# A change to a kernel

A Trainium2 kernel in raw Bass. Each change is traced through the code before it is run; then its result is given, and at the end why.

## The inputs

From the reference program:

~~~python
kernel_name = 'mk_adj_resnorm_d2_adj_r2_864c64'
~~~

The reference program's inputs, by name, type and shape:

~~~text
x: float32 [16, 512, 128]
adj: float32 [16, 512, 512]
L1_gnn_w_se: float32 [3, 128]
L1_gnn_b_se: float32 [3]
L1_gnn_conv1_w: float32 [128, 128, 1]
L1_gnn_bn1_g: float32 [128]
L1_gnn_bn1_b: float32 [128]
L1_gnn_bn1_m: float32 [128]
L1_gnn_bn1_v: float32 [128]
L1_gnn_conv2_w: float32 [128, 128, 17]
L1_gnn_bn2_g: float32 [128]
L1_gnn_bn2_b: float32 [128]
L1_gnn_bn2_m: float32 [128]
L1_gnn_bn2_v: float32 [128]
L1_gnn_w_msg: float32 [128, 128]
L1_gnn_b_msg: float32 [128]
L1_gnn_w_ih: float32 [384, 256]
L1_gnn_b_ih: float32 [384]
L1_gnn_w_hh: float32 [384, 128]
L1_gnn_b_hh: float32 [384]
~~~

## The kernel

This version passes the check below. Parts that the changes do not touch are left out, as marked.

~~~python
from contextlib import ExitStack
import numpy as np
import concourse.bass as bass
from concourse import mybir
F32 = mybir.dt.float32
F32R = mybir.dt.float32r
ALU = mybir.AluOpType
ACT = mybir.ActivationFunctionType
AX = mybir.AxisListType
B, N, D = 16, 512, 128
T = N // 128
SE = 3
TAPS = 17
PAD = TAPS // 2
HT = (TAPS + 1) // 2
HALF = N // 2
HW = HALF + PAD
EPS = 1e-5
MIN_NORM = 1e-15
MAX_NORM = 1.0 - 0.004
ARTANH_MAX = float(np.float32(1 - 1e-07))
WAVES = [0, 1, 4, B]
AHEAD = 4
AHEAD_SUMS = [(4, 8, 8, 6), (3, 7, 8, 4)]
AHEAD_ROOTS = [(0, 12), (12, 26), (26, 36), (36, 48)]
SERIES_BELOW = 0.25
SERIES = [1.0 / (2 * k + 1) for k in range(8)]
(V_G1, V_B1, V_M1, V_V1, V_G2, V_B2, V_M2, V_V2, V_IR, V_IZ, V_IN, V_HR, V_HZ, V_HN, V_SE) = range(15)
N_VEC = 15
# ... lines 30 to 46 left out
def build(nc, x, adj_t, w_conv2, w_gru, w_small, vectors, b_msg, rows_const, ident_in, out):
    with ExitStack() as ctx:
        def sem(name):
            return ctx.enter_context(nc.semaphore(name))
        def sb(name, shape, dt=F32, where=ctx):
            return where.enter_context(nc.sbuf_tensor(name, shape, dt))
        def psum(name):
            return ctx.enter_context(nc.psum_tensor(name, [128, 512], F32))
# ... lines 55 to 62 left out
        conv_hi = sb("conv_hi", [128, 3, HT, 128], F32R)
# ... lines 64 to 91 left out
        x1t = [sb(f"x1t{i}", [128, N]) for i in range(2)]
# ... lines 93 to 110 left out
        filt = sb("filt", [128, 2, HT, 128], where=prep)
# ... lines 112 to 137 left out
        nn = sb("nn", [128, N])
        xd = sb("xd", [128, N])
        o = sb("o", [128, N])
        y2 = sb("y2", [128, T, 128])
# ... lines 142 to 159 left out
        S = {n: sem(n) for n in names}
        def at(b, per, k):
            return b * per + k
        xr_dram = x.rearrange("b (t p) d -> b p t d", p=128)
        adj_dram = adj_t.rearrange("b (t p) i -> b p t i", p=128)
        out_dram = out.rearrange("b (t p) d -> b p t d", p=128)
        def row_of(dram, b):
            return dram[b] if isinstance(b, int) else dram[bass.ds(b, 1)].rearrange("a p t d -> (a p) t d")
        block = ctx.enter_context(nc.Block())
        @block.sync
        def _(sp):
            def load_x(b, par):
                sp.dma_start(x_rows[par][:], row_of(xr_dram, b)).then_inc(S[f"x_in{par}"], 16)
            def load_adj(b, par):
                sp.dma_start(adj_sb[par][:], row_of(adj_dram, b)).then_inc(S[f"adj_in{par}"], 16)
            def load(n, par):
                sp.wait_ge(S["y1_done"], at(n - 2, T, T))
                load_x(n, par)
                sp.wait_ge(S["am_done"], at(n - 2, T, T))
                load_adj(n, par)
            def load_ahead(c):
                b0 = WAVES[2] + AHEAD * c
                sp.dma_start(x_ahead[c % 2][:], x[b0:b0 + AHEAD].rearrange("b (t p) d -> p (b t) d", p=128)
                             ).then_inc(S[f"x_ahead{c % 2}"], 16)
            def store(b, par):
                sp.wait_ge(S["out_done"], at(b, T, T))
                sp.dma_start(row_of(out_dram, b), y_out[par][:]).then_inc(S[f"stored{par}"], 16)
            load_x(0, 0)
            sp.dma_start(vec[:], vectors).then_inc(S["prep_vec"], 16)
            sp.dma_start(rows[:], rows_const).then_inc(S["prep_rows"], 16)
            load_adj(0, 0)
            load_x(1, 1)
            for i in range(2):
                sp.dma_start(x_early[i][:], row_of(xr_dram, 2 + i)).then_inc(S[f"x_early{i}"], 16)
            sp.dma_start(w2_st[:], w_conv2).then_inc(S["prep_w2"], 16)
            sp.dma_start(small_st[:], w_small).then_inc(S["prep_small"], 16)
            sp.dma_start(ident[:], ident_in).then_inc(S["prep_ident"], 16)
            sp.dma_start(gru_st[:], w_gru).then_inc(S["prep_gru"], 16)
            sp.dma_start(bmsg[:], b_msg.rearrange("(a c d) -> a c d", a=1, c=1).to_broadcast([128, T, 128])
                         ).then_inc(S["prep_bmsg"], 16)
            load_adj(1, 1)
            load_ahead(0)
            load_ahead(1)
            sp.wait_ge(S["sum_sq_done"], (WAVES[2] + AHEAD) * T)
            load_ahead(2)
            load(2, 0)
            with sp.Fori(3, B - 1, 2) as n:
                load(n, 1)
                store(n - 3, 0)
                load(n + 1, 0)
                store(n - 2, 1)
            load(B - 1, 1)
            for b in range(B - 4, B):
                store(b, b % 2)
            for par in range(2):
                sp.wait_ge(S[f"stored{par}"], 16 * (B // 2))
        @block.gpsimd
        def _(pool):
# ... lines 218 to 223 left out
            def roots(k0, k1):
                pool.wait_ge(S["sum_sq_done"], k1)
                pool.tensor_tensor(root[:, k0:k1], sum_sq[:, k0:k1], pow_half[:, k0:k1], ALU.pow
                                   ).then_inc(S["root_done"], 1)
            def roots_ahead(part):
                roots(WAVES[2] * T + AHEAD_ROOTS[part][0], WAVES[2] * T + AHEAD_ROOTS[part][1])
            def front_xt(n, par, loaded):
                pool.wait_ge(S[f"x_in{par}"], loaded)
                if isinstance(n, int):
                    pool.wait_ge(S["art_done"], 1 + (n >= WAVES[1]) + (n >= WAVES[2]))
                if not (isinstance(n, int) and n == 0):
                    pool.wait_ge(S["supp_mm"], n)
                a = art[:, n * T:(n + 1) * T] if isinstance(n, int) else art[:, bass.ds(n * T, T)]
                pool.tensor_tensor(xt[:], x_rows[par][:], a.unsqueeze(2).to_broadcast([128, T, 128]), ALU.mult
                                   ).then_inc(S["xt_done"], 1)
            def main_hsum(b):
                pool.wait_ge(S["h_done"], b + 1)
                pool.tensor_tensor(h[:, 2, :], h[:, 0, :], h[:, 1, :], ALU.add).then_inc(S["hsum_done"], 1)
                pool.tensor_tensor(h_hi[:, 2, :], h[:, 0, :], h[:, 1, :], ALU.add).then_inc(S["shi_done"], 1)
                pool.wait_ge(S["hsum_done"], b + 1)
                pool.wait_ge(S["shi_done"], b + 1)
                pool.tensor_tensor(h_lo[:, 2, :], h[:, 2, :], h_hi[:, 2, :].bitcast(F32), ALU.subtract
                                   ).then_inc(S["slo_done"], 1)
            def front_pow_norm(n):
                pool.wait_ge(S["ss_done"], at(n, T, T))
                pool.tensor_tensor(norm0[:], ss[:], pow_half[:, 0:T], ALU.pow).then_inc(S["pow_ns"], 1)
            def front_pow_rstd(n):
                pool.wait_ge(S["ve1_done"], n + 1)
                pool.tensor_tensor(rstd1[:], ve1[:], neg_half_pow[:], ALU.pow).then_inc(S["pow_v1"], 1)
            def tail_xd(t, par):
                pool.wait_ge(S["nn_done"], t + 1)
                pool.tensor_tensor(xd[:], x1t[par][:], nn[:], ALU.subtract).then_inc(S["xd_done"], 1)
            def tail_pow(t):
                pool.wait_ge(S["ve2_done"], t + 1)
                pool.tensor_tensor(rstd2[:], ve2[:], neg_half_pow[:], ALU.pow).then_inc(S["pow_v2"], 1)
            def step(b, par, first=False, front=True, loaded=None, early=None, late=None):
                n, t = b + 1, b - 1
                if front:
                    front_xt(n, 1 - par, loaded)
                if not first:
                    tail_xd(t, 1 - par)
                main_hsum(b)
                if early is not None:
                    roots_ahead(early)
                if front:
                    front_pow_norm(n)
                    front_pow_rstd(n)
                if late is not None:
                    roots_ahead(late)
                if not first:
                    tail_pow(t)
            roots(0, WAVES[1] * T)
            front_xt(0, 0, 16)
            roots(WAVES[1] * T, WAVES[2] * T)
            front_pow_norm(0)
            front_pow_rstd(0)
            step(0, 0, first=True, loaded=16, late=0)
            step(1, 1, loaded=32, early=1, late=2)
            step(2, 0, loaded=32, early=3)
            with pool.Fori(3, B - 1, 2) as b:
                step(b, 1, loaded=8 * b + 24)
                step(b + 1, 0, loaded=8 * b + 24)
            step(B - 1, 1, front=False)
            tail_xd(B - 1, 1)
            tail_pow(B - 1)
        @block.scalar
        def _(act):
            def sum_squares(dst, src, b0, tiles):
                for k in tiles:
                    act.activation(dst[:, k, :], src[:, k, :], ACT.Square, accum_out=sum_sq[:, b0 * T + k:b0 * T + k + 1]
                                   ).then_inc(S["sum_sq_done"], 1)
            def squares_ahead(step, point):
                k0 = sum(AHEAD_SUMS[0]) * step + sum(AHEAD_SUMS[step][:point])
                for k in range(k0, k0 + AHEAD_SUMS[step][point]):
                    c, k_in = divmod(k, AHEAD * T)
                    if k_in == 0:
                        act.wait_ge(S[f"x_ahead{c % 2}"], 16 * (c // 2 + 1))
                    sum_squares(x_ahead[c % 2], x_ahead[c % 2], WAVES[2] + AHEAD * c, (k_in,))
            def logs(wave):
                act.wait_ge(S["ln_ready"], wave + 1)
                c = slice(WAVES[wave] * T, WAVES[wave + 1] * T)
                act.activation(log[:, c], log_arg[:, c], ACT.Ln).then_inc(S["ln_done"], 1)
            def tanh_table():
                act.activation(table_in[:], pow_half[:, 0:1], ACT.Tanh)
            def front_support(n):
                act.wait_ge(S["supp_mm"], n + 1)
                act.activation(supp[:], bank_p[:], ACT.Copy).then_inc(S["supp_out"], 1)
            def front_squares(n):
                act.wait_ge(S["srow_mm"], n + 1)
                for t in range(T):
                    act.activation(supp_sq[:, t, :], bank_x[:, t * 128:(t + 1) * 128], ACT.Square,
                                   accum_out=ss[:, t:t + 1]).then_inc(S["ss_done"], 1)
            def front_tanh(n):
                act.wait_ge(S["norm_done"], n + 1)
                act.activation(th[:], norm[:], ACT.Tanh).then_inc(S["th_done"], 1)
            def front_x1(n, par):
                if not (isinstance(n, int) and n < 2):
                    act.wait_ge(S["y2_done"], n - 1)
                act.wait_ge(S["nb1_done"], n + 1)
                for t in range(T):
                    act.activation(x1_rows[par][:, t, :], y1[:, t, :], ACT.Identity, bias=nbias1[:, t:t + 1],
                                   scale=rstd1[:, t:t + 1]).then_inc(S["x1_done"], 1)
            def front_x1t(n, par):
                act.wait_ge(S["x1t_mm"], n + 1)
                act.activation(x1t_hi[par][:], bank_x[:], ACT.Copy)
                act.activation(x1t[par][:], bank_x[:], ACT.Copy).then_inc(S["x1t_out"], 1)
                act.activation(x1_bias[:], bank_x[:], ACT.Identity, bias=der[:, W_BI2:W_BI2 + 1]
                               ).then_inc(S["x1t_out"], 1)
            def tail_rz(t):
                act.wait_ge(S["r_mm"], t + 1)
                act.activation(tr[:], bank_a[0][:], ACT.Tanh, bias=der[:, W_HR:W_HR + 1], scale=0.5
                               ).then_inc(S["tr_done"], 1)
                act.wait_ge(S["z_mm"], t + 1)
                act.activation(tz[:], bank_a[1][:], ACT.Tanh, bias=der[:, W_HZ:W_HZ + 1], scale=0.5
                               ).then_inc(S["tz_done"], 1)
            def tail_n(t):
                act.wait_ge(S["npre_done"], t + 1)
                act.activation(nn[:], un[:], ACT.Tanh, bias=vec[:, V_IN:V_IN + 1]).then_inc(S["nn_done"], 1)
            def main_h(b):
                act.wait_ge(S["conv1_done"], b + 1)
                for buf, done in ((h, "h_done"), (h_hi, "hhi_done")):
                    act.activation(buf[:, 0:2, PAD // 2:PAD // 2 + HALF], bank_x[:].rearrange("p (m g) -> p g m", g=2),
                                   ACT.Relu, bias=der[:, W_BI1:W_BI1 + 1], scale=der[:, W_SC1:W_SC1 + 1]
                                   ).then_inc(S[done], 1)
            def main_mix(b):
                act.wait_ge(S["se_done"], b + 1)
                act.activation(s_mix[:], bank_y[:], ACT.Identity, bias=der[:, W_NU:W_NU + 1],
                               scale=rows[:, C_MU:C_MU + 1]).then_inc(S["smix_done"], 1)
            def main_ghn(b):
                act.wait_ge(S["ghn_mm"], b + 1)
                act.activation(ghn[:], bank_v[:], ACT.Identity, bias=der[:, W_HHN:W_HHN + 1], scale=0.5
                               ).then_inc(S["ghn_done"], 1)
            def main_msg(b):
                act.wait_ge(S["msgv_done"], b + 1)
                act.activation(msg_hi[:], msg[:], ACT.Relu).then_inc(S["msg_hi_done"], 1)
            def main_tab(b):
                act.wait_ge(S["q_done"], b + 1)
                act.activation(q_hi[:], q[:], ACT.Copy).then_inc(S["qhi_done"], 1)
                act.activation(ta[:], q[:], ACT.Identity, bias=rows[:, C_BA:C_BA + 1], scale=rows[:, C_AA:C_AA + 1]
                               ).then_inc(S["tatb_done"], 1)
                act.activation(tb[:], q[:], ACT.Identity, bias=rows[:, C_BB:C_BB + 1], scale=rows[:, C_AB:C_AB + 1]
                               ).then_inc(S["tatb_done"], 1)
            def main_exp(b, t):
                act.wait_ge(S["dist_mm"], at(b, T, t + 1))
                act.activation(e[:, t, :], bank_a[t % 2][:], ACT.Exp, scale=2.0).then_inc(S["exp_done"], 1)
            def main_amhi(b, t):
                act.wait_ge(S["am_done"], at(b, T, t + 1))
                act.activation(am_hi[:, t, :], e[:, t, :], ACT.Copy).then_inc(S["amhi_done"], 1)
            def main_conv_hi(b):
                act.wait_ge(S["cv_done"], b + 1)
                act.activation(xc_hi[:], cv[:], ACT.Relu).then_inc(S["xc_hi_done"], 1)
            def main_nm_hi(b):
                act.wait_ge(S["nmp_mm"], b + 1)
                act.activation(nm_hi[:], bank_y[:], ACT.Copy).then_inc(S["nm_hi_done"], 1)
            def tail_out(t, par, stored):
                act.wait_ge(S["nb2_done"], t + 1)
                if stored is not None:
                    act.wait_ge(S[f"stored{par}"], stored)
                for k in range(T):
                    act.activation(y_out[par][:, k, :], y2[:, k, :], ACT.Identity, bias=nbias2[:, k:k + 1],
                                   scale=rstd2[:, k:k + 1]).then_inc(S["out_done"], 1)
            def step(b, par, front=True, stored=None):
                n, t = b + 1, b - 1
                early = isinstance(b, int) and b < len(AHEAD_SUMS)
                with_logs = isinstance(b, int) and b == len(AHEAD_SUMS)
                if not (isinstance(b, int) and b < 1):
                    tail_rz(t)
                main_h(b)
                main_mix(b)
                if not (isinstance(b, int) and b < 1):
                    tail_n(t)
                main_tab(b)
                main_msg(b)
                main_ghn(b)
                if front:
                    front_support(n)
                if not (isinstance(b, int) and b < 2):
                    tail_out(b - 2, par, stored)
                if early:
                    squares_ahead(b, 0)
                main_exp(b, 0)
                main_exp(b, 1)
                if front:
                    front_squares(n)
                main_amhi(b, 0)
                main_amhi(b, 1)
                main_exp(b, 2)
                main_exp(b, 3)
                if front:
                    front_tanh(n)
                if early:
                    squares_ahead(b, 1)
                main_amhi(b, 2)
                main_amhi(b, 3)
                if early:
                    squares_ahead(b, 2)
                if with_logs:
                    logs(2)
                    tanh_table()
                if front:
                    front_x1(n, 1 - par)
                main_conv_hi(b)
                main_nm_hi(b)
                if front:
                    front_x1t(n, 1 - par)
                if early:
                    squares_ahead(b, 3)
            act.wait_ge(S["x_in0"], 16)
            sum_squares(x_sq[0], x_rows[0], 0, range(T))
            logs(0)
            act.wait_ge(S["x_in1"], 16)
            sum_squares(x_sq[1], x_rows[1], 1, range(T))
            for i in range(2):
                act.wait_ge(S[f"x_early{i}"], 16)
                sum_squares(x_early[i], x_early[i], 2 + i, range(T))
            act.wait_ge(S["prep_small"], 16)
            act.activation(small_hi[:], small_st[:], ACT.Copy).then_inc(S["small_hi_done"], 1)
            act.wait_ge(S["prep_w2"], 16)
            act.activation(conv_hi[:, 0, :, :], w2_st[:, 0:TAPS:2, :], ACT.Copy).then_inc(S["conv_hi_done"], 1)
            act.wait_ge(S["filt_done"], 1)
            act.activation(conv_hi[:, 1:3, :, :], filt[:], ACT.Copy).then_inc(S["conv_hi_done"], 1)
            logs(1)
            tanh_table()
            front_support(0)
            front_squares(0)
            front_tanh(0)
            act.wait_ge(S["prep_gru"], 16)
            act.activation(gru_hi[:], gru_st[:], ACT.Copy).then_inc(S["gru_hi_done"], 1)
            front_x1(0, 0)
            act.wait_ge(S["vec_done"], 1)
            front_x1t(0, 0)
            step(0, 0)
            step(1, 1)
            step(2, 0)
            step(3, 1)
            step(4, 0, stored=16)
            with act.Fori(5, B - 1, 2) as b:
                step(b, 1, stored=8 * b - 24)
                step(b + 1, 0, stored=8 * b - 8)
            step(B - 1, 1, front=False, stored=8 * (B - 1) - 24)
            tail_rz(B - 1)
            tail_out(B - 2, 0, 8 * (B - 1) - 8)
            tail_n(B - 1)
            tail_out(B - 1, 1, 8 * (B + 1) - 24)
        @block.vector
        def _(dve):
            steps = [0]
            def small(ins):
                steps[0] += 1
                ins.then_inc(S["small_step"], 1)
                dve.wait_ge(S["small_step"], steps[0])
            for buf in (h, h_hi, h_lo):
                v = buf[:] if buf is h else buf[:].bitcast(F32)
                dve.memset(v[:, :, 0:PAD // 2], 0.0)
                dve.memset(v[:, :, PAD // 2 + HALF:HW], 0.0).then_inc(S["pad_done"], 1)
            dve.wait_ge(S["prep_vec"], 16)
            dve.wait_ge(S["prep_rows"], 16)
            dve.tensor_scalar(der[:, W_T1:W_T1 + 1], vec[:, V_V1:V_V1 + 1], EPS, None, ALU.add).then_inc(S["vec_eps"], 1)
            dve.tensor_scalar(der[:, W_T2:W_T2 + 1], vec[:, V_V2:V_V2 + 1], EPS, None, ALU.add).then_inc(S["vec_eps"], 1)
            def series_of(wave):
                c = slice(WAVES[wave] * T, WAVES[wave + 1] * T)
                dve.wait_ge(S["sum_sq_done"], WAVES[wave + 1] * T)
                small(dve.tensor_scalar(inside[:, c], sum_sq[:, c], 1.0, None, ALU.min))
                small(dve.tensor_scalar(series[:, c], inside[:, c], SERIES[-1], None, ALU.mult))
                for k in SERIES[-2:0:-1]:
                    small(dve.scalar_tensor_tensor(series[:, c], series[:, c], k, inside[:, c], ALU.add, ALU.mult))
                small(dve.tensor_scalar(series[:, c], series[:, c], SERIES[0], None, ALU.add))
            def log_in(wave, roots):
                c = slice(WAVES[wave] * T, WAVES[wave + 1] * T)
                dve.wait_ge(S["root_done"], roots)
                small(dve.tensor_scalar(clipped[:, c], root[:, c], MIN_NORM, None, ALU.max))
                small(dve.tensor_scalar(inside[:, c], clipped[:, c], ARTANH_MAX, None, ALU.min))
                small(dve.tensor_scalar(recip[:, c], inside[:, c], -1.0, 1.0, ALU.mult, ALU.add))
                small(dve.reciprocal(recip[:, c], recip[:, c]))
                dve.scalar_tensor_tensor(log_arg[:, c], inside[:, c], 1.0, recip[:, c], ALU.add, ALU.mult
                                         ).then_inc(S["ln_ready"], 1)
                dve.tensor_scalar(small_n[:, c], inside[:, c], SERIES_BELOW, None, ALU.is_lt)
                small(dve.reciprocal(clipped[:, c], clipped[:, c]))
            def art_out(wave):
                c = slice(WAVES[wave] * T, WAVES[wave + 1] * T)
                dve.wait_ge(S["ln_done"], wave + 1)
                small(dve.scalar_tensor_tensor(log[:, c], log[:, c], 0.5, clipped[:, c], ALU.mult, ALU.mult))
                small(dve.tensor_tensor(series[:, c], series[:, c], log[:, c], ALU.subtract))
                small(dve.tensor_tensor(series[:, c], series[:, c], small_n[:, c], ALU.mult))
                dve.tensor_tensor(art[:, c], log[:, c], series[:, c], ALU.add).then_inc(S["art_done"], 1)
            def channel_vectors():
                small(dve.tensor_tensor(der[:, W_HR:W_HR + 2], vec[:, V_IR:V_IR + 2], vec[:, V_HR:V_HR + 2], ALU.add))
                small(dve.tensor_scalar(der[:, W_HR:W_HR + 2], der[:, W_HR:W_HR + 2], 0.5, None, ALU.mult))
                small(dve.tensor_scalar(der[:, W_HHN:W_HHN + 1], vec[:, V_HN:V_HN + 1], 0.5, None, ALU.mult))
                small(dve.tensor_tensor(der[:, W_NU:W_NU + 1], vec[:, V_SE:V_SE + 1], rows[:, C_MU:C_MU + 1], ALU.mult))
                small(dve.tensor_tensor(der[:, W_NU:W_NU + 1], der[:, W_NU:W_NU + 1], rows[:, C_NU:C_NU + 1], ALU.add))
                dve.wait_ge(S["vec_pow"], 1)
                for k, (g, bb, m, sc, bi) in enumerate(((V_G1, V_B1, V_M1, W_SC1, W_BI1),
                                                        (V_G2, V_B2, V_M2, W_SC2, W_BI2))):
                    small(dve.tensor_tensor(der[:, sc:sc + 1], vec[:, g:g + 1], der[:, W_T3 + k:W_T3 + k + 1], ALU.mult))
                    small(dve.tensor_tensor(der[:, bi:bi + 1], vec[:, m:m + 1], der[:, sc:sc + 1], ALU.mult))
                    ins = dve.tensor_tensor(der[:, bi:bi + 1], vec[:, bb:bb + 1], der[:, bi:bi + 1], ALU.subtract)
                ins.then_inc(S["vec_done"], 1)
            def filters():
                dve.wait_ge(S["prep_w2"], 16)
                even = w2_st[:, 0:TAPS:2, :]
                odd = w2_st[:, 1:TAPS:2, :]
                dve.tensor_tensor(filt[:, 0, 0:HT - 1, :], odd, even[:, 0:HT - 1, :], ALU.subtract)
                dve.tensor_scalar(filt[:, 0, HT - 1, :], even[:, HT - 1, :], -1.0, None, ALU.mult)
                dve.tensor_tensor(filt[:, 1, 1:HT, :], odd, even[:, 1:HT, :], ALU.subtract)
                dve.tensor_scalar(filt[:, 1, 0, :], even[:, 0, :], -1.0, None, ALU.mult).then_inc(S["filt_done"], 1)
            def conv_low(g, part, src):
                dve.wait_ge(S["conv_hi_done"], part)
                dve.tensor_tensor(conv_lo[:, g, :, :], src, conv_hi[:, g, :, :].bitcast(F32), ALU.subtract
                                  ).then_inc(S["conv_lo_done"], 1)
            def front_factor(n):
                dve.wait_ge(S["pow_ns"], n + 1)
                dve.tensor_scalar(norm[:], norm0[:], MIN_NORM, None, ALU.max).then_inc(S["norm_done"], 1)
                dve.wait_ge(S["norm_done"], n + 1)
                dve.reciprocal(rnorm[:], norm[:]).then_inc(S["rnorm_done"], 1)
                dve.wait_ge(S["rnorm_done"], n + 1)
                dve.wait_ge(S["th_done"], n + 1)
                dve.scalar_tensor_tensor(fac[:], th[:], MAX_NORM, rnorm[:], ALU.min, ALU.mult).then_inc(S["fac_done"], 1)
            def front_y1(n, par):
                dve.wait_ge(S["fac_done"], n + 1)
                for t in range(T):
                    dve.scalar_tensor_tensor(y1[:, t, :], bank_x[:, t * 128:(t + 1) * 128], fac[:, t:t + 1],
                                             x_rows[par][:, t, :], ALU.mult, ALU.add).then_inc(S["y1_done"], 1)
            def stats(y, st, mv, ve, b, y_sem, y_per, st_sem, mv_sem, ve_sem):
                for t in range(T):
                    dve.wait_ge(S[y_sem], at(b, y_per, min(t + 1, y_per)))
                    dve.bn_stats(st[:, t, :], y[:, t, :]).then_inc(S[st_sem], 1)
                dve.wait_ge(S[st_sem], at(b, T, T))
                dve.tensor_tensor(mv[:, 0, :], st[:, :, 1], st[:, :, 4], ALU.add)
                dve.tensor_tensor(mv[:, 1, :], st[:, :, 1], st[:, :, 4], ALU.subtract)
                dve.tensor_tensor(mv[:, 2, :], st[:, :, 2], st[:, :, 5], ALU.add).then_inc(S[mv_sem], 1)
                dve.wait_ge(S[mv_sem], at(b, 2, 1))
                dve.tensor_scalar(mv[:, 0, :], mv[:, 0, :], 0.5, None, ALU.mult)
                dve.scalar_tensor_tensor(mv[:, 1, :], mv[:, 1, :], 0.25, mv[:, 1, :], ALU.mult, ALU.mult)
                dve.tensor_scalar(mv[:, 2, :], mv[:, 2, :], 1.0 / D, EPS, ALU.mult, ALU.add).then_inc(S[mv_sem], 1)
                dve.wait_ge(S[mv_sem], at(b, 2, 2))
                dve.tensor_tensor(ve[:], mv[:, 1, :], mv[:, 2, :], ALU.add).then_inc(S[ve_sem], 1)
            def front_bias(n):
                dve.wait_ge(S["pow_v1"], n + 1)
                dve.scalar_tensor_tensor(nbias1[:], mv1[:, 0, :], -1.0, rstd1[:], ALU.mult, ALU.mult
                                         ).then_inc(S["nb1_done"], 1)
            def front_x1lo(n, par):
                dve.wait_ge(S["x1t_out"], at(n, 2, 1))
                dve.tensor_tensor(x1t_lo[par][:], x1t[par][:], x1t_hi[par][:].bitcast(F32), ALU.subtract
                                  ).then_inc(S["x1t_lo_done"], 1)
            def tail_un(t):
                dve.wait_ge(S["tr_done"], t + 1)
                dve.wait_ge(S["ghn_done"], t + 1)
                dve.scalar_tensor_tensor(un[:], tr[:], 1.0, ghn[:], ALU.add, ALU.mult).then_inc(S["un_done"], 1)
                dve.wait_ge(S["un_done"], t + 1)
                dve.wait_ge(S["n_mm"], t + 1)
                dve.tensor_tensor(un[:], bank_p[:], un[:], ALU.add).then_inc(S["npre_done"], 1)
            def tail_o(t):
                dve.wait_ge(S["xd_done"], t + 1)
                dve.wait_ge(S["tz_done"], t + 1)
                dve.scalar_tensor_tensor(xd[:], tz[:], 1.0, xd[:], ALU.add, ALU.mult).then_inc(S["gate_done"], 1)
                dve.wait_ge(S["gate_done"], t + 1)
                dve.scalar_tensor_tensor(o[:], xd[:], 0.5, nn[:], ALU.mult, ALU.add).then_inc(S["o_done"], 1)
            def tail_y2(t, par):
                dve.wait_ge(S["out_mm"], t + 1)
                dve.tensor_tensor(y2[:], bank_w[:].rearrange("p (t d) -> p t d", t=T), x1_rows[par][:], ALU.add
                                  ).then_inc(S["y2_done"], 1)
            def tail_stats(t):
                stats(y2, st2, mv2, ve2, t, "y2_done", 1, "st2_done", "mv2_done", "ve2_done")
            def tail_bias(t):
                dve.wait_ge(S["pow_v2"], t + 1)
                dve.scalar_tensor_tensor(nbias2[:], mv2[:, 0, :], -1.0, rstd2[:], ALU.mult, ALU.mult
                                         ).then_inc(S["nb2_done"], 1)
            def main_h(b):
                dve.wait_ge(S["hhi_done"], b + 1)
                dve.tensor_tensor(h_lo[:, 0:2, :], h[:, 0:2, :], h_hi[:, 0:2, :].bitcast(F32), ALU.subtract
                                  ).then_inc(S["hlo_done"], 1)
            def main_q(b):
                dve.wait_ge(S["smix_done"], b + 1)
                dve.scalar_tensor_tensor(q[:], bank_y[:], vec[:, V_SE:V_SE + 1], s_mix[:], ALU.add, ALU.mult
                                         ).then_inc(S["q_done"], 1)
            def main_dab(b):
                dve.wait_ge(S["qhi_done"], b + 1)
                dve.wait_ge(S["tatb_done"], at(b, 2, 2))
                dve.scalar_tensor_tensor(da[:], q_hi[:].bitcast(F32), rows[:, C_CA:C_CA + 1], ta[:], ALU.mult, ALU.add
                                         ).then_inc(S["da_done"], 1)
                dve.scalar_tensor_tensor(db[:], q_hi[:].bitcast(F32), rows[:, C_CB:C_CB + 1], tb[:], ALU.mult, ALU.add
                                         ).then_inc(S["dadb_done"], 1)
            def main_msgv(b):
                if isinstance(b, int) and b == 0:
                    dve.wait_ge(S["prep_bmsg"], 16)
                    dve.wait_ge(S["conv_lo_done"], 3)
                dve.wait_ge(S["msg_mm"], b + 1)
                dve.tensor_tensor(msg[:], bank_w[:].rearrange("p (t d) -> p t d", t=T), bmsg[:], ALU.add
                                  ).then_inc(S["msgv_done"], 1)
            def main_msglo(b):
                dve.wait_ge(S["msg_hi_done"], b + 1)
                dve.scalar_tensor_tensor(msg_lo[:], msg[:], 0.0, msg_hi[:].bitcast(F32), ALU.max, ALU.subtract
                                         ).then_inc(S["msglo_done"], 1)
            def main_am(b, par, t):
                dve.wait_ge(S["exp_done"], at(b, T, t + 1))
                dve.tensor_tensor(e[:, t, :], e[:, t, :], adj_sb[par][:, t, :], ALU.mult).then_inc(S["am_done"], 1)
            def main_amlo(b, t):
                dve.wait_ge(S["amhi_done"], at(b, T, t + 1))
                dve.tensor_tensor(am_lo[:, t, :], e[:, t, :], am_hi[:, t, :].bitcast(F32), ALU.subtract
                                  ).then_inc(S["amlo_done"], 1)
            def main_conv(b):
                dve.wait_ge(S["conv2_done"], b + 1)
                dve.wait_ge(S["x1t_out"], at(b, 2, 2))
                xb = x1_bias[:].rearrange("p (m g) -> p g m", g=2)
                zv = cz[:].rearrange("p (g m) -> p g m", g=2)
                for g in range(2):
                    ins = dve.scalar_tensor_tensor(zv[:, g, :], bank_p[:, 0:HALF], der[:, W_SC2:W_SC2 + 1],
                                                   xb[:, g, :], ALU.mult, ALU.add)
                ins.then_inc(S["cz_done"], 1)
                dve.wait_ge(S["cz_done"], b + 1)
                dve.scalar_tensor_tensor(cv[:].rearrange("p (m g) -> p g m", g=2),
                                         bank_c[:].rearrange("p (g m) -> p g m", g=2), der[:, W_SC2:W_SC2 + 1],
                                         zv, ALU.mult, ALU.add).then_inc(S["cv_done"], 1)
            def main_conv_lo(b):
                dve.wait_ge(S["xc_hi_done"], b + 1)
                dve.scalar_tensor_tensor(xc_lo[:], cv[:], 0.0, xc_hi[:].bitcast(F32), ALU.max, ALU.subtract
                                         ).then_inc(S["xc_lo_done"], 1)
            def main_nm_lo(b):
                dve.wait_ge(S["nm_hi_done"], b + 1)
                dve.tensor_tensor(nm_lo[:], bank_y[:], nm_hi[:].bitcast(F32), ALU.subtract).then_inc(S["nm_lo_done"], 1)
            def step(b, par, first=False, front=True, wave=None):
                n, t = b + 1, b - 1
                if not first:
                    tail_un(t)
                main_h(b)
                main_q(b)
                main_msgv(b)
                if wave == 2:
                    series_of(2)
                main_dab(b)
                if not first:
                    tail_o(t)
                main_msglo(b)
                main_am(b, par, 0)
                main_am(b, par, 1)
                if not first:
                    tail_y2(t, 1 - par)
                main_amlo(b, 0)
                main_amlo(b, 1)
                if front:
                    front_factor(n)
                    front_y1(n, 1 - par)
                main_am(b, par, 2)
                main_am(b, par, 3)
                if wave == 2:
                    log_in(2, 2 + len(AHEAD_ROOTS))
                if front:
                    stats(y1, st1, mv1, ve1, n, "y1_done", T, "st1_done", "mv1_done", "ve1_done")
                main_amlo(b, 2)
                if front:
                    front_bias(n)
                main_amlo(b, 3)
                main_conv(b)
                main_conv_lo(b)
                if wave == 2:
                    art_out(2)
                main_nm_lo(b)
                if front:
                    front_x1lo(n, 1 - par)
                if not first:
                    tail_stats(t)
                if not first:
                    tail_bias(t)
            series_of(0)
            log_in(0, 1)
            art_out(0)
            filters()
            channel_vectors()
            series_of(1)
            log_in(1, 2)
            art_out(1)
            dve.wait_ge(S["small_hi_done"], 1)
            dve.tensor_tensor(small_lo[:], small_st[:], small_hi[:].bitcast(F32), ALU.subtract).then_inc(S["small_lo_done"], 1)
            conv_low(0, 1, w2_st[:, 0:TAPS:2, :])
            front_factor(0)
            front_y1(0, 0)
            stats(y1, st1, mv1, ve1, 0, "y1_done", T, "st1_done", "mv1_done", "ve1_done")
            front_bias(0)
            conv_low(1, 2, filt[:, 0, :, :])
            front_x1lo(0, 0)
            dve.wait_ge(S["gru_hi_done"], 1)
            dve.tensor_tensor(gru_lo[:], gru_st[:], gru_hi[:].bitcast(F32), ALU.subtract).then_inc(S["gru_lo_done"], 1)
            conv_low(2, 2, filt[:, 1, :, :])
            step(0, 0, first=True)
            step(1, 1)
            step(2, 0, wave=2)
            with dve.Fori(3, B - 1, 2) as b:
                step(b, 1)
                step(b + 1, 0)
            step(B - 1, 1, front=False)
            tail_un(B - 1)
            tail_o(B - 1)
            tail_y2(B - 1, 1)
            tail_stats(B - 1)
            tail_bias(B - 1)
        @block.tensor
        def _(pe):
            def passes(out_ap, w_hi, w_lo, v_hi, v_lo, start=True, stop=True):
                pe.matmul(out_ap, w_hi, v_hi, start=start, stop=False)
                pe.matmul(out_ap, w_lo, v_hi, start=False, stop=False)
                return pe.matmul(out_ap, w_hi, v_lo, start=False, stop=stop)
            def front_support(n, par, loaded):
                pe.wait_ge(S[f"adj_in{par}"], loaded)
                pe.wait_ge(S["xt_done"], n + 1)
                for t in range(T):
                    last = pe.matmul(bank_p[:], xt[:, t, :], adj_sb[par][:, t, :], start=t == 0, stop=t == T - 1)
                last.then_inc(S["supp_mm"], 1)
            def front_rows(n):
                pe.wait_ge(S["supp_out"], n + 1)
                for t in range(T):
                    last = pe.transpose(bank_x[:, t * 128:(t + 1) * 128], supp[:, t * 128:(t + 1) * 128], ident[:])
                last.then_inc(S["srow_mm"], 1)
            def front_x1t(n, par):
                for t in range(T):
                    pe.wait_ge(S["x1_done"], at(n, T, t + 1))
                    last = pe.transpose(bank_x[:, t * 128:(t + 1) * 128], x1_rows[par][:, t, :], ident[:])
                last.then_inc(S["x1t_mm"], 1)
            def tail_rows(t):
                pe.wait_ge(S["o_done"], t + 1)
                for k in range(T):
                    last = pe.transpose(bank_w[:, k * 128:(k + 1) * 128], o[:, k * 128:(k + 1) * 128], ident[:])
                last.then_inc(S["out_mm"], 1)
            def conv_part(b, p, which):
                out_ap = (bank_p[:, 0:HALF], bank_c[:, 0:HALF], bank_c[:, HALF:N])[p]
                sig = (2, 1, 0)[p]
                w = conv_lo if which == 1 else conv_hi
                v = h_lo if which == 2 else h_hi
                for s in range(HT):
                    last = pe.matmul(out_ap, w[:, p, s, :], v[:, sig, s:s + HALF],
                                     start=which == 0 and s == 0, stop=which == 2 and s == HT - 1)
                return last
            def dist(b, t):
                pe.matmul(bank_a[t % 2][:], da[:, t * 128:(t + 1) * 128], db[:], start=True, stop=True
                          ).then_inc(S["dist_mm"], 1)
            def gate(out_ap, g, src, v_hi, v_lo, start, stop):
                return passes(out_ap, gru_hi[:, 3 * src + g, :], gru_lo[:, 3 * src + g, :], v_hi, v_lo, start, stop)
            def step(b, par, first=False, front=True, loaded=None):
                n, t = b + 1, b - 1
                xh, xl = x1t_hi[par], x1t_lo[par]
                pe.wait_ge(S["x1t_out"], at(b, 2, 2))
                pe.wait_ge(S["x1t_lo_done"], b + 1)
                passes(bank_x[:], small_hi[:, 0, :], small_lo[:, 0, :], xh[:], xl[:]).then_inc(S["conv1_done"], 1)
                if not first:
                    pe.wait_ge(S["nm_lo_done"], b)
                passes(bank_y[:], small_hi[:, 1, :], small_lo[:, 1, :], xh[:], xl[:]).then_inc(S["se_done"], 1)
                if first:
                    pe.wait_ge(S["gru_lo_done"], 1)
                else:
                    pe.wait_ge(S["ghn_done"], b)
                gate(bank_v[:], 2, 0, xh[:], xl[:], True, True).then_inc(S["ghn_mm"], 1)
                if not first:
                    pe.wait_ge(S["msgv_done"], b)
                for k in range(T):
                    tile = slice(k * 128, (k + 1) * 128)
                    ins = passes(bank_w[:, tile], xh[:, tile], xl[:, tile], small_hi[:, 2, :], small_lo[:, 2, :])
                ins.then_inc(S["msg_mm"], 1)
                if front:
                    if not first:
                        pe.wait_ge(S["npre_done"], b)
                    front_support(n, 1 - par, loaded)
                if first:
                    pe.wait_ge(S["conv_lo_done"], 3)
                pe.wait_ge(S["hlo_done"], b + 1)
                conv_part(b, 1, 0)
                conv_part(b, 1, 1)
                pe.wait_ge(S["dadb_done"], b + 1)
                if not first:
                    pe.wait_ge(S["tr_done"], b)
                dist(b, 0)
                if not first:
                    pe.wait_ge(S["tz_done"], b)
                dist(b, 1)
                if front:
                    pe.wait_ge(S["hhi_done"], b + 1)
                    front_rows(n)
                conv_part(b, 1, 2)
                if not first:
                    pe.wait_ge(S["msgv_done"], b + 1)
                    tail_rows(t)
                conv_part(b, 2, 0)
                for k in (2, 3):
                    pe.wait_ge(S["exp_done"], at(b, T, k - 1))
                    dist(b, k)
                conv_part(b, 2, 1)
                conv_part(b, 2, 2)
                if not front:
                    pe.wait_ge(S["npre_done"], b)
                pe.wait_ge(S["slo_done"], b + 1)
                conv_part(b, 0, 0)
                conv_part(b, 0, 1)
                conv_part(b, 0, 2).then_inc(S["conv2_done"], 1)
                pe.wait_ge(S["q_done"], b + 1)
                pe.wait_ge(S["msglo_done"], b + 1)
                for k in range(T):
                    pe.wait_ge(S["amlo_done"], at(b, T, k + 1))
                    ins = passes(bank_y[:], msg_hi[:, k, :], msg_lo[:, k, :], am_hi[:, k, :], am_lo[:, k, :],
                                 start=k == 0, stop=k == T - 1)
                ins.then_inc(S["nmp_mm"], 1)
                pe.wait_ge(S["exp_done"], at(b, T, 4))
                gate(bank_a[0][:], 0, 0, xh[:], xl[:], True, False)
                gate(bank_a[1][:], 1, 0, xh[:], xl[:], True, False)
                if front:
                    front_x1t(n, 1 - par)
                pe.wait_ge(S["cv_done"], b + 1)
# ... lines 829 to 835 left out
                gate(bank_a[1][:], 1, 2, nm_hi[:], nm_lo[:], False, True).then_inc(S["z_mm"], 1)
            front_support(0, 0, 16)
            pe.wait_ge(S["prep_ident"], 16)
            front_rows(0)
            front_x1t(0, 0)
            pe.wait_ge(S["small_lo_done"], 1)
            pe.wait_ge(S["pad_done"], 3)
            step(0, 0, first=True, loaded=16)
            with pe.Fori(1, B - 1, 2) as b:
                step(b, 1, loaded=8 * b + 24)
                step(b + 1, 0, loaded=8 * b + 24)
            step(B - 1, 1, front=False)
            tail_rows(B - 1)
def kernel(**inputs):
# ... lines 850 to 876 left out
    args = [nc.dram_tensor(f"in_{k}", a.shape, _mybir.dt.from_np(a.dtype), kind="ExternalInput").ap()
            for k, a in arrays.items()]
    args.append(nc.dram_tensor("out_0", (B, N, D), _mybir.dt.float32, kind="ExternalOutput").ap())
# ... lines 880 to 883 left out
~~~

## The check

Each version is built for the chip and then run in the instruction-level simulator with its race detector on. The run must end, and the outputs must be finite and agree with the reference within bounds. A version can fail by a data race, a semaphore race, a deadlock, NaN or inf, wrong values, a read of memory that it has not written, or a refusal by the build. The simulator fills memory that was never written with NaN and refuses most reads of bytes that still belong to an earlier tile. The race detector takes semaphore waits and drains, with what follows from them, as order. Queue order serves between TensorE's matmuls and transposes, except in the row-tile case below; on another engine it does not order a compute instruction's write after an earlier compute instruction's read, whatever the distance. It also counts as data races, when nothing orders them, two engines on one PSUM bank and 32-partition quadrant, reads included; two matmuls from different row tiles of one tiling mode into one bank and quadrant; and two Pool instructions in which different Q7 cores both read or both write the same 16 partitions, the cores being counted from each operand's start partition. A wait on an engine's compute instruction covers its earlier compute instructions. Most reads of SBUF or PSUM bytes last written under another tensor's name are refused, padding included.

## Change 1, to the kernel above

~~~diff
--- before.py
+++ after.py
@@ -284,7 +284,6 @@
                 step(b, 1, loaded=8 * b + 24)
                 step(b + 1, 0, loaded=8 * b + 24)
             step(B - 1, 1, front=False)
-            tail_xd(B - 1, 1)
             tail_pow(B - 1)
         @block.scalar
         def _(act):
@@ -303,6 +302,9 @@
                 act.wait_ge(S["ln_ready"], wave + 1)
                 c = slice(WAVES[wave] * T, WAVES[wave + 1] * T)
                 act.activation(log[:, c], log_arg[:, c], ACT.Ln).then_inc(S["ln_done"], 1)
+            def filter_high(k):
+                act.wait_ge(S["filt_done"], k + 1)
+                act.activation(conv_hi[:, 1 + k, :, :], filt[:, k, :, :], ACT.Copy).then_inc(S["conv_hi_done"], 1)
             def tanh_table():
                 act.activation(table_in[:], pow_half[:, 0:1], ACT.Tanh)
             def front_support(n):
@@ -431,6 +433,7 @@
             act.wait_ge(S["x_in0"], 16)
             sum_squares(x_sq[0], x_rows[0], 0, range(T))
             logs(0)
+            tanh_table()
             act.wait_ge(S["x_in1"], 16)
             sum_squares(x_sq[1], x_rows[1], 1, range(T))
             for i in range(2):
@@ -440,13 +443,13 @@
             act.activation(small_hi[:], small_st[:], ACT.Copy).then_inc(S["small_hi_done"], 1)
             act.wait_ge(S["prep_w2"], 16)
             act.activation(conv_hi[:, 0, :, :], w2_st[:, 0:TAPS:2, :], ACT.Copy).then_inc(S["conv_hi_done"], 1)
-            act.wait_ge(S["filt_done"], 1)
-            act.activation(conv_hi[:, 1:3, :, :], filt[:], ACT.Copy).then_inc(S["conv_hi_done"], 1)
+            front_support(0)
+            filter_high(0)
+            front_squares(0)
+            filter_high(1)
+            front_tanh(0)
             logs(1)
             tanh_table()
-            front_support(0)
-            front_squares(0)
-            front_tanh(0)
             act.wait_ge(S["prep_gru"], 16)
             act.activation(gru_hi[:], gru_st[:], ACT.Copy).then_inc(S["gru_hi_done"], 1)
             front_x1(0, 0)
@@ -462,8 +465,8 @@
                 step(b + 1, 0, stored=8 * b - 8)
             step(B - 1, 1, front=False, stored=8 * (B - 1) - 24)
             tail_rz(B - 1)
+            tail_n(B - 1)
             tail_out(B - 2, 0, 8 * (B - 1) - 8)
-            tail_n(B - 1)
             tail_out(B - 1, 1, 8 * (B + 1) - 24)
         @block.vector
         def _(dve):
@@ -524,16 +527,17 @@
                 even = w2_st[:, 0:TAPS:2, :]
                 odd = w2_st[:, 1:TAPS:2, :]
                 dve.tensor_tensor(filt[:, 0, 0:HT - 1, :], odd, even[:, 0:HT - 1, :], ALU.subtract)
-                dve.tensor_scalar(filt[:, 0, HT - 1, :], even[:, HT - 1, :], -1.0, None, ALU.mult)
+                dve.tensor_scalar(filt[:, 0, HT - 1, :], even[:, HT - 1, :], -1.0, None, ALU.mult).then_inc(S["filt_done"], 1)
                 dve.tensor_tensor(filt[:, 1, 1:HT, :], odd, even[:, 1:HT, :], ALU.subtract)
                 dve.tensor_scalar(filt[:, 1, 0, :], even[:, 0, :], -1.0, None, ALU.mult).then_inc(S["filt_done"], 1)
             def conv_low(g, part, src):
                 dve.wait_ge(S["conv_hi_done"], part)
                 dve.tensor_tensor(conv_lo[:, g, :, :], src, conv_hi[:, g, :, :].bitcast(F32), ALU.subtract
                                   ).then_inc(S["conv_lo_done"], 1)
-            def front_factor(n):
+            def front_norm(n):
                 dve.wait_ge(S["pow_ns"], n + 1)
                 dve.tensor_scalar(norm[:], norm0[:], MIN_NORM, None, ALU.max).then_inc(S["norm_done"], 1)
+            def front_factor(n):
                 dve.wait_ge(S["norm_done"], n + 1)
                 dve.reciprocal(rnorm[:], norm[:]).then_inc(S["rnorm_done"], 1)
                 dve.wait_ge(S["rnorm_done"], n + 1)
@@ -649,6 +653,8 @@
                 main_h(b)
                 main_q(b)
                 main_msgv(b)
+                if not (isinstance(b, int) and b < 2):
+                    tail_bias(b - 2)
                 if wave == 2:
                     series_of(2)
                 main_dab(b)
@@ -662,18 +668,20 @@
                 main_amlo(b, 0)
                 main_amlo(b, 1)
                 if front:
+                    front_norm(n)
+                main_am(b, par, 2)
+                if front:
                     front_factor(n)
                     front_y1(n, 1 - par)
-                main_am(b, par, 2)
                 main_am(b, par, 3)
                 if wave == 2:
                     log_in(2, 2 + len(AHEAD_ROOTS))
                 if front:
                     stats(y1, st1, mv1, ve1, n, "y1_done", T, "st1_done", "mv1_done", "ve1_done")
                 main_amlo(b, 2)
+                main_amlo(b, 3)
                 if front:
                     front_bias(n)
-                main_amlo(b, 3)
                 main_conv(b)
                 main_conv_lo(b)
                 if wave == 2:
@@ -683,28 +691,27 @@
                     front_x1lo(n, 1 - par)
                 if not first:
                     tail_stats(t)
-                if not first:
-                    tail_bias(t)
             series_of(0)
             log_in(0, 1)
             art_out(0)
-            filters()
             channel_vectors()
             series_of(1)
+            filters()
             log_in(1, 2)
-            art_out(1)
             dve.wait_ge(S["small_hi_done"], 1)
             dve.tensor_tensor(small_lo[:], small_st[:], small_hi[:].bitcast(F32), ALU.subtract).then_inc(S["small_lo_done"], 1)
             conv_low(0, 1, w2_st[:, 0:TAPS:2, :])
+            front_norm(0)
             front_factor(0)
             front_y1(0, 0)
             stats(y1, st1, mv1, ve1, 0, "y1_done", T, "st1_done", "mv1_done", "ve1_done")
+            art_out(1)
             front_bias(0)
             conv_low(1, 2, filt[:, 0, :, :])
             front_x1lo(0, 0)
             dve.wait_ge(S["gru_hi_done"], 1)
             dve.tensor_tensor(gru_lo[:], gru_st[:], gru_hi[:].bitcast(F32), ALU.subtract).then_inc(S["gru_lo_done"], 1)
-            conv_low(2, 2, filt[:, 1, :, :])
+            conv_low(2, 3, filt[:, 1, :, :])
             step(0, 0, first=True)
             step(1, 1)
             step(2, 0, wave=2)
@@ -712,7 +719,10 @@
                 step(b, 1)
                 step(b + 1, 0)
             step(B - 1, 1, front=False)
+            tail_bias(B - 2)
             tail_un(B - 1)
+            dve.wait_ge(S["nn_done"], B)
+            dve.tensor_tensor(xd[:], x1t[1][:], nn[:], ALU.subtract).then_inc(S["xd_done"], 1)
             tail_o(B - 1)
             tail_y2(B - 1, 1)
             tail_stats(B - 1)
@@ -787,6 +797,9 @@
                 pe.wait_ge(S["hlo_done"], b + 1)
                 conv_part(b, 1, 0)
                 conv_part(b, 1, 1)
+                if not front:
+                    conv_part(b, 1, 2)
+                    conv_part(b, 2, 0)
                 pe.wait_ge(S["dadb_done"], b + 1)
                 if not first:
                     pe.wait_ge(S["tr_done"], b)
@@ -797,11 +810,12 @@
                 if front:
                     pe.wait_ge(S["hhi_done"], b + 1)
                     front_rows(n)
-                conv_part(b, 1, 2)
+                    conv_part(b, 1, 2)
                 if not first:
                     pe.wait_ge(S["msgv_done"], b + 1)
                     tail_rows(t)
-                conv_part(b, 2, 0)
+                if front:
+                    conv_part(b, 2, 0)
                 for k in (2, 3):
                     pe.wait_ge(S["exp_done"], at(b, T, k - 1))
                     dist(b, k)
~~~

### Trace

1. Hunks in order.
 - Pool: the last `tail_xd(B - 1, 1)` goes (`xd`, `xd_done`).
 - ACT: `filter_high(k)` is added (`filt`, `conv_hi`, `filt_done`, `conv_hi_done`).
 - ACT start: an extra `tanh_table()` after `logs(0)`; the front of block 0 moves before `logs(1)`, with the filter copies between its parts.
 - ACT end: `tail_n(B - 1)` moves in front of `tail_out(B - 2, ...)` (`nn`, `y2`, `nbias2`, `rstd2`).
 - DVE: `filt_done` gets two increments; `front_factor` is split into `front_norm` and the rest; `tail_bias(b - 2)` moves to after `main_msgv(b)`; `main_am(b, par, 2)` and `front_bias` move.
 - DVE start: `filters()` and `art_out(1)` move; `conv_low(2, 3, ...)`.
 - DVE end: `tail_bias(B - 2)`, and an inline subtraction into `xd`.
 - PE: in the last step, `conv_part(b, 1, 2)` and `conv_part(b, 2, 0)` move ahead of the distances (`bank_c`).

2. Filters. Does each copy see its half? `filt_done` reaches 1 on the last write of `filt[:, 0]` and 2 on that of `filt[:, 1]`; a wait covers earlier DVE instructions. `conv_hi_done` goes 1, 2, 3, all from ACT. `conv_low(1, 2, ...)` reads `conv_hi[:, 1]`, the second copy, and `conv_low(2, 3, ...)` the third. The counts match.

3. Does the reordered start form a cycle? ACT `front_support(0)` needs `supp_mm` 1, then `xt_done` 1, then `art_done` 1 from `art_out(0)`, which needs only `logs(0)`. `filter_high` needs `filters()`, which has no wait on a later ACT item. `front_tanh(0)` needs `norm_done` 1, set after `conv_low(0, 1, ...)`, whose `conv_hi_done` 1 precedes `front_support(0)` on ACT. DVE `front_factor(0)` needs `th_done` 1. `logs(1)` needs `ln_ready` 2, set earlier on DVE by `log_in(1, 2)`. `art_out(1)` needs `ln_done` 2, which has no dependence on later DVE work. No cycle appears.

4. The early `tanh_table()` reads `pow_half[:, 0:1]`. `logs(0)` waits `ln_ready` 1, DVE waited `root_done` 1 before it, and that Pool power itself reads `pow_half`. The write of `pow_half` stands in left-out lines; if it comes earlier on Pool, this chain covers it.

5. Split norm, step b. `front_norm(n)` rewrites `norm`; its earlier readers were the reciprocal (`rnorm_done` waited) and the ACT Tanh (`th_done` waited) in the previous `front_factor`. `main_am(b, par, 2)` then waits `exp_done` 4b+3. ACT issues `main_exp(b, 2)` before `front_tanh(n)`, so it does not need the tanh. `front_bias` after `main_amlo(b, 3)`: that needs `amhi_done` 4b+4, issued on ACT before `front_x1(n)`, the consumer of `nb1_done`. No loop.

6. Moved `tail_bias(b - 2)`, for b = 2, 3, ..., 15. At b = 2 it waits `pow_v2` 1, set by Pool at the end of its step 1 from `ve2_done` 1 of DVE step 1. ACT `tail_out(b - 2)` waits `nb2_done` b-1, which DVE now gives after `main_msgv(b)`; on ACT `main_mix(b)` comes before it, so `smix_done` is available to DVE. Is `nbias2` overwritten under `tail_out(b - 3)`? That ran in ACT step b-1, and `main_q(b)` waited `smix_done` b+1, a later ACT instruction. Ordered. `mv2` is rewritten in `tail_stats(b - 1)` only after waits on `st2_done`, given by later DVE instructions than the read. Ordered too.

7. Last step on PE. `bank_c[:, 0:HALF]` still finishes with `conv_part(b, 1, 2)` before `conv_part(b, 2, 0)` starts with `start=True`. The Trainium skill's PSUM page says a first matmul clears the bits of the whole bank; the first group is complete then, so nothing is lost. `hlo_done` 16 covers `h_hi` and `h_lo`, since `main_h` on DVE waited `hhi_done`. This holds.

8. The inline `xd` at the end. DVE waits `nn_done` 16, which followed `npre_done` 16, a DVE instruction after `tail_o(14)`; the old reads of `xd` are thus covered. `x1t[1]` was written by ACT well before its `tail_n(15)`. `xd_done`: Pool's fifteenth increment was waited for in `tail_o(14)` before DVE adds the sixteenth, so the two incrementing engines are ordered.

9. The end of ACT. Now: `tail_rz(15)`, `tail_n(15)`, `tail_out(14, 0, 112)`, `tail_out(15, ...)`. Is `nn` free for `tail_n(15)`? Its readers are Pool's xd(14) and DVE's o(14); `npre_done` 16 comes after both. Yes.

10. What did the old position of `tail_out(14)` protect? `tail_out(14)` reads `y2[:, k, :]`, with `nbias2` and `rstd2`. `y2` is a single buffer: `y2 = sb("y2", [128, T, 128])`. DVE overwrites it in `tail_y2(15)`. In a normal step, `tail_y2(b - 1)` comes after `main_am`, whose `exp_done` wait covers ACT's `tail_out(b - 2)`. At b = 15 this covers `tail_out(13)` only.
 Before the change, `tail_n(15)` stood after `tail_out(14)` on ACT, so `nn_done` 16 covered its reads; Pool's xd(15), then `xd_done`, then `tail_o(15)` carried it on.

11. After the change, which wait reaches `tail_out(14)` before `tail_y2(15)`? DVE after step 15 waits:
 - `pow_v2` 15, from Pool's `tail_pow(14)`, which needs only `ve2_done` 15;
 - `tr_done` 16, `ghn_done` 16 and `n_mm` 16, from ACT instructions in or before `tail_rz(15)` and from PE;
 - `nn_done` 16, from `tail_n(15)`, now in front of `tail_out(14)`;
 - `xd_done` 16, its own; `tz_done` 16, from `tail_rz(15)`; `gate_done` 16, its own;
 - `out_mm` 16, from PE's `tail_rows(15)`, which waits `o_done` 16.
 None follows `tail_out(14)`. Nor does PE wait on it: after `z_mm` 16, PE has only `tail_rows(B - 1)`. The unseen lines in the PE step come before that `z_mm` increment, and `tail_rz(15)` waits for it, so they cannot wait on `tail_out(14)`. `out_done` is awaited by SP alone.

12. So the write `dve.tensor_tensor(y2[:], ...)` for 15 is unordered with ACT's four reads of `y2` for 14. The same gap lets Pool's `tail_pow(15)` rewrite `rstd2`, behind `ve2_done` 16, and `tail_bias(15)` rewrite `nbias2`, while `tail_out(14)` may still read them. `tail_out(14)` also waits `stored0` 112, a store that may lag, which widens the window.

13. Weighing. No cycle, uncovered count or illegal operand was found. The fault is the moved `tail_n(B - 1)`: it breaks the only order between the reads of `y2`, `rstd2` and `nbias2` for block 14 and their rewriting for block 15. It is missing on every schedule, whether or not the values come out right, and the race detector judges by semaphore order. Forecast: a data race on `y2` between ACT and DVE at the tail.

Verdict before the run: it fails with a data race (chance of passing: 4 in 100).

### Result

The version failed with a data race.

~~~text
RaceCondition: Single-core race (core 0)
WRITE(y2) without proper synchronization with prior op READ(y2) which is Activation instruction #676, but this WRITE is only synchronized with Activation instructions through #675.
Prior Instruction I-937 : ACT Activation wait:S[stored0]>=112 out=[dt.float32@y_out0_set:[[512, 128], [1, 128]]] in=[dt.float32@y2_set:[[512, 128], [1, 128]], dt.float32@nbias2_set:[[4, 128], [1, 1]], dt.float32@rstd2_set:[[4, 128], [1, 1]], 0] func=ActivationFunctionType.Identity  update:S[out_done]++1
Current Instruction I-1801 : DVE TensorTensor wait:S[out_mm]>=16 out=[dt.float32@y2_set:[[512, 128], [1, 512]]] in=[dt.float32@bank_w_set:[[512, 128], [1, 512]], dt.float32@x1_rows1_set:[[512, 128], [1, 512]]] op=AluOpType.add  update:S[y2_done]++1
~~~

## Trying a fix

Steps 10 to 12 found this fault: Activation #676 (I-937, with `stored0` 112) is a `tail_out(14)` read of `y2`, and I-1801 is `tail_y2(15)`. DVE needs `out_done` 60 before that write; waiting there keeps the early `tail_n(B - 1)` and also protects `rstd2` and `nbias2`.

~~~diff
--- before.py
+++ after.py
@@ -725,4 +725,5 @@
             dve.tensor_tensor(xd[:], x1t[1][:], nn[:], ALU.subtract).then_inc(S["xd_done"], 1)
             tail_o(B - 1)
+            dve.wait_ge(S["out_done"], at(B - 2, T, T))
             tail_y2(B - 1, 1)
             tail_stats(B - 1)
~~~

`at(B - 2, T, T)` is 14 * 4 + 4 = 60, reached by the fourth activation of `tail_out(14)`. Its needs, `nb2_done` 15 and `stored0` 112, rest on `tail_bias(B - 2)` and the store of block 12, so no cycle arises. All `out_done` increments come from ACT in order. Pool's `tail_pow(15)` follows through `ve2_done` 16, and `tail_bias(15)` stands later on DVE. A second fault hidden in the short remaining tail is the main risk. Chance of passing: 93 in 100.

The patched version passed the check.

The pass confirms that the wait at 60 orders the four reads of `tail_out(14)` before `tail_y2(15)`; the patched version was not run on a chip. It cures the fault, since every read is finished before the buffer is rewritten. It gives up only the unsafe overlap of `tail_y2(15)` with `tail_out(14)`; the early `tail_n(B - 1)` and `tail_o(B - 1)` stay ahead of the wait. No other printed place needs the same mend.

## Why change 1 failed

The deciding rule comes from the check's text: between ACT and DVE only semaphore waits and drains, with what follows from them, give order. Before the change, the place of `tail_n(B - 1)` behind `tail_out` on ACT carried that order on to DVE.

On a chip the overwrite is possible (not run): the Trainium skill's architecture page says engines run in parallel and unsynchronized access to one memory is a real hazard. ACT may still wait for a store while DVE writes, giving wrong output.

The trace in hindsight. The forecast of the trace was right. Steps 10 and 11 decided it and hold: the old place of `tail_n(15)` was found to be the only cover, and each DVE wait that step 11 lists was followed to its source.

Step 11 omits `un_done` 16, which is DVE's own increment and reaches none of the reads in `tail_out(14)`.

Step 12's further hazards, on `rstd2` and `nbias2`, are closed in the patched version by the same wait: it precedes `tail_stats(B - 1)`, hence `ve2_done` 16 and Pool's power, and `tail_bias(B - 1)`.

Step 4 rests on left-out lines for `pow_half`; the pass of the patched version shows no objection in the simulator.

To carry over. When an instruction whose semaphore another engine awaits is moved ahead of reads on its own engine, list which buffers that wait used to release, and find another wait that covers those reads before each of those buffers is rewritten.
